# A change to a kernel

A Trainium2 kernel in Tile for eight cores. Each change is traced through the code before it is run; then its result is given, and at the end why.

## The inputs

From the reference program:

~~~python
kernel_name = 'mk_recurrent_d1_jaxref_r4_c70a21'
~~~

The reference program's inputs, by name, type and shape, before any split over the cores:

~~~text
L0_attn_x: bfloat16 [4, 1024, 256]
L0_attn_W_q: bfloat16 [256, 256]
L0_attn_W_k: bfloat16 [256, 256]
L0_attn_W_v: bfloat16 [256, 256]
L0_attn_W_o: bfloat16 [256, 256]
L0_ffn_wqkv: bfloat16 [2, 256, 1536]
L0_ffn_q_scale: bfloat16 [2, 64]
L0_ffn_k_scale: bfloat16 [2, 64]
L0_ffn_wo: bfloat16 [2, 512, 256]
L0_ffn_ln_g: bfloat16 [2, 256]
L0_ffn_ln_b: bfloat16 [2, 256]
L0_ffn_w1: bfloat16 [2, 256, 1364]
L0_ffn_b1: bfloat16 [2, 1364]
L0_ffn_w2: bfloat16 [2, 682, 256]
L0_ffn_b2: bfloat16 [2, 256]
~~~

## The kernel

This version passes the check below.

~~~python
import contextlib
import ml_dtypes
import numpy as np
from concourse import bass, mybir
from concourse.kernels.custom_comms.operand import DstId, remote_transfer
from concourse.kernels.custom_comms.subchip_allgather import plan
from concourse.libnrt import TRN2_NUM_CORES_PER_NODE, PhysicalAddress, get_dma_mask_from_physical, logical_to_physical_core_id
BF = mybir.dt.bfloat16
F32 = mybir.dt.float32
AF = mybir.ActivationFunctionType
ALU = mybir.AluOpType
ENG = mybir.EngineType
GROUPS = [list(range(8))]
HID = 682
LN_EPS = 1e-5
DH = 64
FILLS = [[0, 2, 2, 1, 1, 1, 3, 4, 4, 2, 2, 1], [1, 2, 1, 1, 1, 1, 3, 3, 2, 1, 1, 1]]
T = [slice(256, 512), slice(0, 256)]
ORDER = (2, 3, 0, 1)
SEGS = [[(1, 0, 2, 0), (3, 2, 2, 256)], [(0, 0, 1, 0), (2, 1, 2, 128), (4, 3, 1, 384)]]
def input_shard_spec():
    return {
        "L0_attn_x": (("core_a", "core_b"), None, None),
        "L0_attn_W_q": ("hbm", None),
        "L0_attn_W_k": ("hbm", None),
        "L0_attn_W_v": ("hbm", None),
    }
def _tables():
    half = np.arange(0, DH, 2, dtype=np.float64)
    inv = 1.0 / 10000.0 ** (half / DH)
    t = np.arange(-128, 512, dtype=np.float64)
    fr = t[:, None] * inv[None, :]
    base = (half + 0.4 * DH) / (1.4 * DH)
    sc = base[None, :] ** ((t[:, None] - 192.0) / 64.0)
    cos, sin = np.cos(fr), np.sin(fr)
    cols = [(cos * sc).T[:, 128:], (sin * sc).T[:, 128:], (cos / sc).T, (sin / sc).T]
    return np.concatenate(cols, 1).astype(ml_dtypes.bfloat16)
def _consts():
    out = np.zeros((128, 512), np.float32)
    p = np.arange(128)
    out[:, 0:128] = np.eye(128)
    out[:, 128:256] = np.eye(128) - 1.0 / 256.0
    out[:, 256:384] = np.where(p[None, :] > p[:, None], -1e30, 0.0)
    out[:, 384:512] = p[:, None] // 32 == p[None, :] // 32
    return out.astype(ml_dtypes.bfloat16)
def gather(tc, every, fin, halves):
    NODE = TRN2_NUM_CORES_PER_NODE
    same = plan(2, 0) == plan(2, 1)
    with tc.collective(replica_groups=GROUPS, shared_outs=[every[:]], sems=2, alternate_barrier_sems=True) as cc:
        for i in halves:
            for arm in tc.SwitchCoreId([ENG.Pool], n=NODE if same else 4 * NODE):
                node = arm.node_id_4 & 1
                first = arm.logical % NODE // 8 * 8
                cores = [logical_to_physical_core_id(first + r, node, trn_type="TRN2") for r in range(8)]
                me = arm.logical % 8
                pa = PhysicalAddress.from_phys(cores[0])
                masks = [get_dma_mask_from_physical(c, cores[0]) for c in cores]
                for n in range(2):
                    if n == i:
                        cc.remote_dma_fused([remote_transfer(dst_ids=[DstId(rid=pa.rid, pnc=pa.pnc)], dma_engine_mask=masks[me], remote_sem=cc.sems[i].sem, src=fin[:, i, :], dst=every[:, i, me, :])])
                    if i == 1 and me == 0:
                        cc.wait_inc(cc.sems[n], sum(m.bit_count() for m in masks), acquire=[every[:, n]])
def chunk(c):
    return (c * 128, 128 if c < 5 else 42)
def kernel(tc, ins, outs):
    nc = tc.nc
    sel_np = np.zeros((8, 128, 2), np.float32)
    sel_np[1::2, :, 0] = 1.0
    consts = (nc.inline_tensor(sel_np.reshape(8 * 128, 2), name="sel_tab"), nc.inline_tensor(_tables(), name="rot_tab"), nc.inline_tensor(_consts(), name="cst_tab"))
    pids = (nc.vector.partition_id(), nc.sync.partition_id())
    with tc.tile_pool(name="chk", bufs=1) as chk:
        unsafe = program(tc, ins, outs, consts, pids, chk)
        with tc.If(unsafe != 0):
            program(tc, ins, outs, consts, pids, None)
def program(tc, ins, outs, consts, pids, chk):
    nc = tc.nc
    out = outs[0]
    x = ins["L0_attn_x"]
    mmul = nc.tensor.matmul
    sel_d, tab_d, cst_d = consts
    pid_v, pid_s = pids
    exact = chk is None
    if not exact:
        rcs = chk.tile([128, 128], F32, name="rcs")
        rok = chk.tile([128, 128], F32, name="rok")
        cnt = chk.tile([128, 1], F32, name="cnt")
        cntb = chk.tile([128, 1], BF, name="cntb")
        cnts = chk.tile([128, 8, 1], BF, name="cnts")
        bad = chk.tile([1, 8], F32, name="bad")
        badi = chk.tile([1, 1], mybir.dt.int32, name="badi")
    with contextlib.ExitStack() as ctx:
        E = ctx.enter_context
        cst = E(tc.tile_pool(name="cst", bufs=1))
        wk = E(tc.tile_pool(name="wk", bufs=2))
        psS = E(tc.psum_pool(name="psS", bufs=3))
        psA = E(tc.psum_pool(name="psA", bufs=1))
        psM = E(tc.psum_pool(name="psM", bufs=1))
        E(tc.manual_schedule(engines={ENG.Activation, ENG.DVE, ENG.PE, ENG.Pool}))
        def mm():
            return psM.tile([128, 512], F32, name="mm", tag="mm")
        def mmb():
            return psM.tile([128, 1024], BF, name="mmb", tag="mm")
        def S2():
            return psS.tile([128, 2, 512], F32, name="S2", tag="S2")
        def S2b():
            return psS.tile([128, 2, 1024], BF, name="S2b", tag="S2")
        def rsqrt(dst, src, bias):
            nc.scalar.activation(dst, src, AF.Ln, bias=bias)
            nc.scalar.activation(dst, dst, AF.Exp, scale=-0.5)
        nc.scalar.preload_act_table_set("natural_log_exp_and_others")
        wsrc = cst.tile([128, 512], BF, name="wsrc")
        nc.gpsimd.memset(wsrc[:], 0.5)
        def pre(p, n):
            for _ in range(n):
                mmul(p, wsrc[:, 0:128], wsrc[:], start=True, stop=True)
        hv = pid_v % 2
        half = cst.tile([128, 1], BF, name="half")
        nc.vector.tensor_copy(half[:], wsrc[:, bass.ds(hv * 256, 1)])
        epsc = cst.tile([128, 1], F32, name="epsc")
        nc.gpsimd.memset(epsc[:], LN_EPS)
        tiny = cst.tile([128, 1], F32, name="tiny")
        nc.gpsimd.memset(tiny[:], 1e-30)
        xs = cst.tile([128, 8, 256], BF, name="xs")
        xv = x.rearrange("b (n p) d -> p (b n) d", p=128)
        for i in range(4):
            (nc.sync if i % 2 == 0 else nc.scalar).dma_start(out=xs[:, 2 * i : 2 * i + 2, :], in_=xv[:, 2 * i : 2 * i + 2, :])
        cons = cst.tile([128, 512], BF, name="cons")
        nc.sync.dma_start(out=cons[:], in_=cst_d[:, :])
        ident, cen, negM, heads = cons[:, 0:128], cons[:, 128:256], cons[:, 256:384], cons[:, 384:512]
        wA = {}
        for n in ("q", "k", "v"):
            wA[n] = cst.tile([128, 256], BF, name="wA" + n)
            nc.scalar.dma_start(out=wA[n][:], in_=ins["L0_attn_W_" + n][:, :])
        wrot = [cst.tile([128, 2, 2, 2, 8, 32], BF, name=f"wrot{l}", tag="wrot") for l in range(2)]
        wqkv = [cst.tile([128, 2, 1536], BF, name=f"wqkv{l}", tag="wqkv") for l in range(2)]
        wo = [cst.tile([128, 4, 256], BF, name=f"wo{l}") for l in range(2)]
        w1 = [cst.tile([128, 2, 2 * HID], BF, name=f"w1{l}") for l in range(2)]
        w2 = [cst.tile([128, 6, 256], BF, name=f"w2{l}") for l in range(2)]
        rowt = cst.tile([33, 4 * 256 + 2 * HID], BF, name="rowt")
        rows = [rowt[0:1, :], rowt[32:33, :]]
        qks = [cst.tile([128, 128], BF, name=f"qks{l}") for l in range(2)]
        tab = cst.tile([128, 2304], BF, name="tab")
        tabq = [cst.tile([128, 2, 2, 512], BF, name=f"tabq{l}", tag="tabq") for l in range(2)]
        tabk = [cst.tile([128, 2, 2, 640], BF, name=f"tabk{l}", tag="tabk") for l in range(2)]
        woA = cst.tile([128, 2, 256], BF, name="woA")
        sel = cst.tile([128, 2], F32, name="sel")
        def load_qkv(l, eng):
            eng.dma_start(out=qks[l][:, 0:64], in_=ins["L0_ffn_q_scale"][l : l + 1, :].to_broadcast([128, 64]))
            eng.dma_start(out=qks[l][:, 64:128], in_=ins["L0_ffn_k_scale"][l : l + 1, :].to_broadcast([128, 64]))
            if l == 0:
                for i in range(4):
                    eng.dma_start(out=tab[32 * i : 32 * i + 32, :], in_=tab_d[:, :])
            eng.dma_start(out=wqkv[l][:], in_=ins["L0_ffn_wqkv"][l].rearrange("(k p) n -> p k n", p=128))
        def load_rest(l, eng):
            eng.dma_start(out=wo[l][:], in_=ins["L0_ffn_wo"][l].rearrange("(k p) n -> p k n", p=128))
            eng.dma_start(out=rows[l][:, 0:256], in_=ins["L0_ffn_ln_g"][l : l + 1, :])
            eng.dma_start(out=rows[l][:, 256:512], in_=ins["L0_ffn_ln_b"][l : l + 1, :])
            eng.dma_start(out=rows[l][:, 512:768], in_=ins["L0_ffn_b2"][l : l + 1, :])
            eng.dma_start(out=rows[l][:, 1024 : 1024 + 2 * HID], in_=ins["L0_ffn_b1"][l : l + 1, :])
            eng.dma_start(out=w1[l][:], in_=ins["L0_ffn_w1"][l].rearrange("(k p) n -> p k n", p=128))
            eng.dma_start(out=w2[l][:, 0:5, :], in_=ins["L0_ffn_w2"][l, 0:640].rearrange("(k p) n -> p k n", p=128))
            eng.dma_start(out=w2[l][0:42, 5, :], in_=ins["L0_ffn_w2"][l, 640:682])
        load_qkv(0, nc.sync)
        nc.sync.dma_start(out=sel[:], in_=sel_d[bass.ds(pid_s * 128, 128), :])
        load_rest(0, nc.sync)
        nc.sync.dma_start(out=woA[:], in_=ins["L0_attn_W_o"].rearrange("(k p) n -> p k n", p=128))
        load_rest(1, nc.sync)
        load_qkv(1, nc.sync)
        WT = {n: cst.tile([128, 2, 2, 4, 32], BF, name="WT" + n) for n in ("q", "k")}
        for n in ("q", "k"):
            nc.gpsimd.memset(WT[n][:], 0.0)
        xnT = cst.tile([128, 2, 129 + 1024], BF, name="xnT")
        nc.gpsimd.memset(xnT[:, :, 0:129], 0.0)
        VA = cst.tile([128, 8, 8, 17], BF, name="VA")
        nc.gpsimd.memset(VA[:, :, :, 16:17], 1.0)
        ones = cst.tile([128, 64], BF, name="ones")
        nc.gpsimd.memset(ones[:], 1.0)
        zrow = cst.tile([33, 128], BF, name="zrow")
        nc.gpsimd.memset(zrow[:], 0.0)
        inv256 = cst.tile([128, 128], BF, name="inv256")
        nc.gpsimd.memset(inv256[:], 1.0 / 256.0)
        ncen = cst.tile([128, 128], BF, name="ncen")
        nc.gpsimd.memset(ncen[:], -1.0 / 256.0)
        WTv = cst.tile([128, 2, 128], BF, name="WTv")
        QT = cst.tile([128, 2, 1024], BF, name="QT")
        KT = cst.tile([128, 2, 1024], BF, name="KT")
        KM = cst.tile([128, 4, 2, 1024], BF, name="KM", tag="KM")
        for i in range(2):
            nc.gpsimd.memset(KM[:].bitcast(F32)[:, :, :, 256 * i : 256 * i + 256], 0.0)
        woT = cst.tile([128, 3, 256], BF, name="woT")
        oA = cst.tile([128, 8, 2, 4, 16], BF, name="oA")
        oP = cst.tile([128, 512], BF, name="oP")
        def k_apart(half):
            for j in range(4):
                r, t = slice(32 * j, 32 * j + 32), slice(512 * half, 512 * half + 512)
                nc.gpsimd.tensor_copy(KM[r, j, :, t], KT[r, :, t])
        def a_prep():
            pt = S2b()
            for i, n in enumerate(("k", "q", "v")):
                for k in range(2):
                    nc.tensor.transpose(pt[:, 0, 256 * i + 128 * k : 256 * i + 128 * k + 128], wA[n][:, 128 * k : 128 * k + 128], ident)
            for i, n in enumerate(("k", "q", "v")):
                for k in range(2):
                    v = pt[:, 0, 256 * i + 128 * k : 256 * i + 128 * k + 128]
                    if n == "v":
                        nc.scalar.copy(out=WTv[:, k, :], in_=v)
                    else:
                        nc.scalar.copy(out=WT[n][:, k, :, :, 0:16], in_=v.rearrange("p (g h d) -> p g h d", g=2, h=4))
        def a_qkv():
            half = 0
            tok = slice(129 + 512 * half, 129 + 512 * half + 512)
            for n, dst in (("k", KT), ("q", QT)):
                S = S2()
                for g in range(2):
                    for k in range(2):
                        mmul(S[:, g, :], WT[n][:, k, g].rearrange("p a b -> p (a b)"), xnT[:, k, tok], start=(k == 0), stop=(k == 1))
                nc.scalar.copy(out=dst[:, :, 512 * half : 512 * half + 512], in_=S[:])
                if n == "k":
                    k_apart(0)
            yield
            p = mm()
            for b in range(4):
                for k in range(2):
                    mmul(p[:, 128 * b : 128 * b + 128], xnT[:, k, 129 + 512 * half + 128 * b : 257 + 512 * half + 128 * b], WTv[:, k, :], start=(k == 0), stop=(k == 1))
            nc.scalar.copy(out=VA[:, 4 * half : 4 * half + 4, :, 0:16], in_=p[:].rearrange("p (n h d) -> p n h d", n=4, h=8))
        def a_qkv1():
            tok = slice(641, 1153)
            for n, dst in (("k", KT), ("q", QT)):
                S = S2()
                for g in range(2):
                    for k in range(2):
                        mmul(S[:, g, :], WT[n][:, k, g].rearrange("p a b -> p (a b)"), xnT[:, k, tok], start=(k == 0), stop=(k == 1))
                nc.scalar.copy(out=dst[:, :, 512:1024], in_=S[:])
                if n == "k":
                    k_apart(1)
                yield
            p = S2()[:, 0, :]
            for b in range(4):
                for k in range(2):
                    mmul(p[:, 128 * b : 128 * b + 128], xnT[:, k, 641 + 128 * b : 769 + 128 * b], WTv[:, k, :], start=(k == 0), stop=(k == 1))
            nc.scalar.copy(out=VA[:, 4:8, :, 0:16], in_=p.rearrange("p (n h d) -> p n h d", n=4, h=8))
        def a_units(depth):
            pend = []
            def group(qh, g):
                acc, nk = [], 4 * qh + 4
                def pv(kb, hp, P):
                    if not acc:
                        acc.append(psA.tile([128, 4, 4, 17], F32, name="acc", tag="acc"))
                    for j in range(2):
                        jj = 2 * hp + j
                        for q in range(max(0, kb - 4 * qh), 4):
                            mmul(acc[0][:, q, jj, :], P[:, j, 128 * q : 128 * q + 128], VA[:, kb, 4 * g + jj, :], start=(kb == 0 and jj == 0 and q == 0), stop=(kb == nk - 1 and jj == 3 and q == 3))
                    if (kb, hp) == (nk - 1, 1):
                        u0 = 64 + 32 * qh + 16 * g
                        rc = wk.tile([128, 16], F32, name="rcA") if exact else rcs[:, u0 : u0 + 16]
                        rc = rc[:, 0:16].rearrange("p (a b) -> p a b", a=4)
                        nc.vector.reciprocal(rc.unsqueeze(3), acc[0][:, :, :, 16:17])
                        nc.vector.tensor_tensor(oA[:, 4 * qh : 4 * qh + 4, g], acc[0][:, :, :, 0:16], rc.unsqueeze(3).to_broadcast([128, 4, 4, 16]), op=ALU.mult)
                return pv
            for qh in range(2):
                for g in range(2):
                    nk = 4 * qh + 4
                    pv = group(qh, g)
                    if exact:
                        nmA = wk.tile([128, 4, 4], BF, name="nmA")
                        for q in range(4):
                            n = 128 * (4 * qh + q + 1)
                            for jj in range(4):
                                r = slice(32 * jj, 32 * jj + 32)
                                S = S2()
                                lhs = QT[r, g, 512 * qh + 128 * q : 512 * qh + 128 * q + 128]
                                for b in range((n + 511) // 512):
                                    w = min(512, n - 512 * b)
                                    last = n <= 512 * b + 512
                                    mmul(S[:, b, 0:w], lhs, KT[r, g, 512 * b : 512 * b + w], start=True, stop=not last)
                                    if last:
                                        mmul(S[:, b, w - 128 : w], ident, negM, start=False, stop=True)
                                mx = wk.tile([128, 1], F32, name="mx")
                                nc.vector.tensor_reduce(mx[:], S[:].rearrange("p a b -> p (a b)")[:, 0:n], axis=mybir.AxisListType.X, op=ALU.max)
                                nc.vector.tensor_scalar(nmA[:, q, jj : jj + 1], mx[:], -1.0, None, op0=ALU.mult)
                    for kb in range(nk):
                        q0 = max(0, (kb - 4 * qh) * 128)
                        for hp in range(2):
                            S = S2()
                            for j in range(2):
                                jj = 2 * hp + j
                                mmul(S[:, j, q0:512], KM[:, jj, g, 128 * kb : 128 * kb + 128], QT[:, g, 512 * qh + q0 : 512 * qh + 512], start=True, stop=not exact)
                                for q in range(q0 // 128, 4) if exact else ():
                                    mmul(S[:, j, 128 * q : 128 * q + 128], nmA[:, q, jj : jj + 1].to_broadcast([128, 128]), ident, start=False, stop=(q == 3))
                            P = wk.tile([128, 2, 512], BF, name="PA", bufs=depth + 2)
                            nc.scalar.activation(P[:, :, q0:512], S[:, :, q0:512], AF.Exp, scale=0.25)
                            if kb >= 4 * qh:
                                v = P[:, :, q0 : q0 + 128]
                                nc.gpsimd.affine_select(v, v, pattern=[[0, 2], [1, 128]], base=0, channel_multiplier=-1, compare_op=ALU.is_ge, fill=0.0)
                            pend.append((pv, kb, hp, P))
                            if len(pend) > depth:
                                f, *a = pend.pop(0)
                                f(*a)
                            yield
            for f, *a in pend:
                f(*a)
        mv8 = cst.tile([128, 8, 2], F32, name="mv8")
        nm8 = cst.tile([128, 8], F32, name="nm8")
        rs8 = cst.tile([128, 8], F32, name="rs8")
        xn8 = cst.tile([128, 8, 256], BF, name="xn8", tag="h")
        def ln_stats(i):
            st = wk.tile([128, 6], F32, name="st")
            nc.vector.bn_stats(st[:], xs[:, i, :])
            nc.vector.bn_aggr(mv8[:, i, :], st[:])
        def ln_rs(g):
            rs = rs8[:, 4 * g : 4 * g + 4]
            rsqrt(rs, mv8[:, 4 * g : 4 * g + 4, 1], epsc[:])
            nc.vector.scalar_tensor_tensor(nm8[:, 4 * g : 4 * g + 4], mv8[:, 4 * g : 4 * g + 4, 0], -1.0, rs, op0=ALU.mult, op1=ALU.mult)
        def ln_xn(i, act):
            if act:
                nc.scalar.activation(xn8[:, i, :], xs[:, i, :], AF.Identity, scale=rs8[:, i : i + 1], bias=nm8[:, i : i + 1])
            else:
                nc.vector.tensor_scalar(xn8[:, i, :], xs[:, i, :], mv8[:, i, 0:1], rs8[:, i : i + 1], op0=ALU.subtract, op1=ALU.mult)
        def ln_tr(g, act, n):
            pt = S2b()
            for i in range(4 * g, 4 * g + 4):
                for k in range(2):
                    c = 512 * k + 128 * (i - 4 * g)
                    nc.tensor.transpose(pt[:, 0, c : c + 128], xn8[:, i, k * 128 : k * 128 + 128], ident)
            o, v = xnT[:, :, 129 + g * 512 : 641 + g * 512], pt[:, 0, :].rearrange("p (k t) -> p k t", k=2)
            if act:
                nc.scalar.copy(out=o, in_=v)
            else:
                nc.vector.tensor_copy(o, v)
            pre(S2()[:, 0, :], n)
        qc = [cst.tile([128, 4], F32, name=f"qc{l}") for l in range(2)]
        gb = [cst.tile([128, 6], F32, name=f"gb{l}") for l in range(2)]
        b1c = [cst.tile([128, 12], F32, name=f"b1c{l}") for l in range(2)]
        def prep_rot(l):
            wv = wqkv[l][:, :, 0:1024].rearrange("p k (i h s d) -> p k i h s d", i=2, h=8, s=2)
            for r in range(2):
                for k in range(2):
                    nc.gpsimd.tensor_copy(wrot[l][:, k, :, r], wv[:, k, :, :, r])
        def prep_scales(l):
            pc = mm()
            for i in range(4):
                for j in range(4):
                    mmul(pc[32 * j : 32 * j + 32, i : i + 1], qks[l][0:1, 32 * i : 32 * i + 32], ones[0:1, 0:1], start=True, stop=True, tile_position=(0, 32 * j))
            nc.vector.tensor_copy(qc[l][:], pc[:, 0:4])
        def prep_tab(l):
            for i, t in enumerate((tabq[l], tabk[l])):
                n = 512 + 128 * i
                for cs in range(2):
                    for r in range(2):
                        nc.vector.tensor_scalar(t[:, cs, r, :], tab[:, 1024 * i + n * cs : 1024 * i + n * cs + n], qc[l][:, 2 * i + r : 2 * i + r + 1], None, op0=ALU.mult)
                    yield
        def prep_ffn(l):
            o1 = ones[32 * l : 32 * l + 1, 0:1]
            S = mm()
            pc, pb = S[:, 0:6], S[:, 16:28]
            for j in range(3):
                for k in range(2):
                    mmul(pc[:, 2 * j + k : 2 * j + k + 1], rows[l][:, 256 * j + 128 * k : 256 * j + 128 * k + 128], o1, start=True, stop=True)
            nc.vector.tensor_copy(gb[l][:], pc[:, 0:6])
            lnb = wk.tile([128, 2], BF, name="lnb")
            nc.vector.tensor_copy(lnb[:], pc[:, 2:4])
            yield
            mmul(pb[:, 0:12], zrow[32 * l : 32 * l + 1, :], zrow[32 * l : 32 * l + 1, 0:12], start=True, stop=False)
            cols = [(part, c, *chunk(c)) for part in range(2) for c in range(6)]
            for part, c, s, w in cols:
                mmul(pb[0:w, 6 * part + c : 6 * part + c + 1], rows[l][:, 1024 + part * HID + s : 1024 + part * HID + s + w], o1, start=False, stop=False)
            for part, c, s, w in sorted(cols, key=lambda a: a[3]):
                for k in range(2):
                    mmul(pb[0:w, 6 * part + c : 6 * part + c + 1], w1[l][:, k, part * HID + s : part * HID + s + w], lnb[:, k : k + 1], start=False, stop=(part == 1 and c == 4 and k == 1))
            nc.vector.tensor_copy(b1c[l][:], pb[:, 0:12])
        def pair_exchange(recv, send):
            NODE = TRN2_NUM_CORES_PER_NODE
            same = plan(2, 0) == plan(2, 1)
            with tc.collective(replica_groups=GROUPS, shared_outs=[recv], sems=1, alternate_barrier_sems=True) as cc:
                for arm in tc.SwitchCoreId([ENG.Pool], n=NODE if same else 4 * NODE):
                    me = arm.logical % NODE
                    peer = logical_to_physical_core_id(me ^ 1, arm.node_id_4 & 1, trn_type="TRN2")
                    mask = get_dma_mask_from_physical(arm.pa.phys, peer)
                    pa = PhysicalAddress.from_phys(peer)
                    cc.remote_dma_fused([remote_transfer(dst_ids=[DstId(rid=pa.rid, pnc=pa.pnc)], dma_engine_mask=mask, remote_sem=cc.sems[0].sem, src=send(me % 2), dst=recv)])
                cc.wait_inc(cc.sems[0], 16, acquire=[recv])
        class Unit:
            def __init__(self, l, xin, qkT, i, G, n_pre=0):
                self.l, self.i = l, i
                self.own = own = G < 2
                self.n = n = 512 if own else 256
                self.q = qkT[:, i, G, :, 128:640] if own else qkT[:, 1, :, :, 0:128]
                self.tt = wk.tile([128, 2, 2, 512], BF, name="tt", bufs=2)
                self.sq = wk.tile([128, 2, 512], BF, name="sq", bufs=2)
                self.sb = wk.tile([128, 2, 512], BF, name="sb", bufs=3)
                self.S = S2()
                pre(self.S[:, 0, :], n_pre)
                for g, k in ((G, 0), (G, 1)) if own else ((0, 0), (0, 1), (1, 0), (1, 1)):
                    for r in range(2):
                        o = self.S[:, r, :] if own else self.S[:, r, 128 * g : 128 * g + 128]
                        w = wrot[l][:, k, i, r, 4 * g : 4 * g + 4].rearrange("p h d -> p (h d)")
                        mmul(o, w, xin[:, k, 129 - k : 641 - k] if own else xin[:, k, 1 - k : 129 - k], start=(k == 0), stop=(k == 1))
            def copy(self):
                nc.scalar.copy(out=self.sb[:, :, 0 : self.n], in_=self.S[:, :, 0 : self.n])
            def squares(self):
                b = self.sb[:, :, 0 : self.n]
                nc.vector.tensor_tensor(self.sq[:, :, 0 : self.n], b, b, op=ALU.mult)
            def products(self):
                if self.own:
                    t = tabk[self.l][:, :, :, 128:640] if self.i else tabq[self.l][:]
                    nc.vector.tensor_tensor(self.tt[:], self.sb[:].unsqueeze(1).to_broadcast([128, 2, 2, 512]), t, op=ALU.mult)
                    return
                b = self.sb[:, :, 0:256].rearrange("p r (c t) -> p r c t", c=2)
                for cs in range(2):
                    o = self.tt[:, cs, :, 0:256].rearrange("p r (c t) -> p r c t", c=2)
                    nc.vector.tensor_tensor(o, b, tabk[self.l][:, cs, :, 0:128].unsqueeze(2).to_broadcast([128, 2, 2, 128]), op=ALU.mult)
            def adds(self, eng):
                v = lambda cs, r: self.tt[:, cs, r, 0 : self.n] if self.own else self.tt[:, cs, r, 0 : self.n].rearrange("p (c t) -> p c t", c=2)
                o = lambda r: self.q[:, r] if self.own else self.q[:, :, r]
                eng.tensor_tensor(o(0), v(0, 0), v(1, 1), op=ALU.subtract)
                eng.tensor_tensor(o(1), v(0, 1), v(1, 0), op=ALU.add)
            def sums(self):
                self.ps = mm()
                for r in range(2):
                    mmul(self.ps[:, 0 : self.n], heads, self.sq[:, r, 0 : self.n], start=(r == 0), stop=(r == 1))
            def inv(self):
                self.ri = wk.tile([128, 512], F32, name="ri", bufs=3)
                ln = wk.tile([128, 512], F32, name="lnr", bufs=1)
                nc.scalar.activation(ln[:, 0 : self.n], self.ps[:, 0 : self.n], AF.Ln, bias=tiny[:])
                nc.scalar.activation(self.ri[:, 0 : self.n], ln[:, 0 : self.n], AF.Exp, scale=-0.5)
            def scale(self):
                w = self.n if self.own else 128
                for g in range(self.n // w):
                    q = self.q if self.own else self.q[:, g]
                    ri = self.ri[:, w * g : w * g + w].unsqueeze(1).to_broadcast([128, 2, w])
                    nc.vector.scalar_tensor_tensor(q, ri, 1e12, q, op0=ALU.min, op1=ALU.mult)
        def b_v(l, xin, vt, b, n, copy, n_pre=0):
            S = S2()
            pre(S[:, 0, :], n_pre)
            for i in range(n):
                c0 = (b + i) * 128 + 1
                for k in range(2):
                    mmul(S[:, i, :], xin[:, k, c0 - k : c0 - k + 128], wqkv[l][:, k, 1024:1536], start=(k == 0), stop=(k == 1))
            copy(vt[:, b : b + n, :, 0:64], S[:, 0:n].rearrange("p n (a b) -> p n a b", a=8))
        if exact:
            nmB = cst.tile([128, 8, 5, 1], BF, name="nmB")
            hal = cst.tile([128, 1], BF, name="hal")
            nc.vector.tensor_scalar(hal[:], sel[:, 0:1], 1.0, 1e30, op0=ALU.subtract, op1=ALU.mult)
        def b_max(qkT, G):
            for j in range(4):
                p = slice(32 * j, 32 * j + 32)
                S = S2()
                for w in range(4):
                    o = S[:, w // 2, 256 * (w % 2) : 256 * (w % 2) + 256]
                    for r in range(2):
                        mmul(o, qkT[p, 0, G, r, 128 + 128 * w : 256 + 128 * w], qkT[p, 1, G, r, 128 * w : 128 * w + 256], start=(r == 0 and w % 2 == 0), stop=False, tile_position=(32 * j, 0))
                    if w == 0:
                        mmul(o[:, 0:128], ident, hal[:].to_broadcast([128, 128]), start=False, stop=False)
                    mmul(o[:, 0:128], negM, ident, start=False, stop=False)
                    mmul(o[:, 128:256], ident, negM, start=False, stop=(w % 2 == 1))
                mx = wk.tile([128, 4], F32, name="mxB")
                nc.vector.tensor_reduce(mx[:].rearrange("p (a b) -> p a b", a=2), S[:].rearrange("p a (b c) -> p a b c", b=2), axis=mybir.AxisListType.X, op=ALU.max)
                nc.vector.tensor_scalar(nmB[:, 4 * G + j, 0:4, 0], mx[:], -1.0, None, op0=ALU.mult)
                nc.vector.tensor_tensor(nmB[:, 4 * G + j, 4], nmB[:, 4 * G + j, 0], hal[:], op=ALU.add)
        def b_score(qkT, G, t, n):
            if exact and t == 0:
                b_max(qkT, G)
            S = [S2(), S2()]
            pre(S[0][:, 0, :], n)
            for kb, w, n, c in SEGS[t]:
                for r in range(2):
                    for j in range(4):
                        p = slice(32 * j, 32 * j + 32)
                        mmul(S[j // 2][:, j % 2, c : c + 128 * n], qkT[p, 1, G, r, kb * 128 : kb * 128 + 128], qkT[p, 0, G, r, 128 + w * 128 : 128 + (w + n) * 128], start=(c == 0 and r == 0), stop=False, tile_position=(32 * j, 0))
            Ps = []
            for a in range(2):
                for j in range(2):
                    for i in range(4) if exact else ():
                        m = nmB[:, 4 * G + 2 * a + j, 4 if t == 1 and i == 0 else i]
                        mmul(S[a][:, j, 128 * i : 128 * i + 128], m.to_broadcast([128, 128]), ident, start=False, stop=False)
                    mmul(S[a][:, j, :].rearrange("p (a b) -> p a b", a=4)[:, t::2, :], negM, ident.unsqueeze(1).to_broadcast([128, 2, 128]), start=False, stop=True)
                P = wk.tile([128, 2, 4, 128], BF, name="P", bufs=6)
                nc.scalar.activation(P[:].rearrange("p a b c -> p a (b c)"), S[a][:], AF.Exp, scale=8.0)
                v = P[:, :, 1 - t :: 2, :]
                nc.gpsimd.affine_select(v, v, pattern=[[0, 2], [0, 2], [-1, 128]], base=0, channel_multiplier=1, compare_op=ALU.is_ge, fill=0.0)
                Ps.append(P)
            return Ps
        def b_pv(l, vt, hp, Ps):
            oN = wk.tile([128, 4, 2, 64], BF, name="oN", bufs=3)
            num = S2()
            for j in range(2):
                nv = num[:, j, 0:260].rearrange("p (w d) -> p w d", w=4)
                for t in range(2):
                    for kb, w, n, c in SEGS[t]:
                        for i in range(n):
                            mmul(nv[:, w + i, :], Ps[t][:, j, c // 128 + i, :], vt[:, kb, 2 * hp + j, :], start=(t == 0 and c + i == 0), stop=(t == 1 and c + 128 * i == 384))
            nv = num[:, :, 0:260].rearrange("p j (w d) -> p j w d", w=4)
            u0 = 32 * l + 8 * hp
            rc = wk.tile([128, 8], F32, name="rc") if exact else rcs[:, u0 : u0 + 8]
            rc = rc[:, 0:8].rearrange("p (a b) -> p a b", a=2)
            nc.vector.reciprocal(rc.unsqueeze(3), nv[:, :, :, 64:65])
            nc.vector.tensor_tensor(oN[:].rearrange("p w j d -> p j w d"), nv[:, :, :, 0:64], rc.unsqueeze(3).to_broadcast([128, 2, 4, 64]), op=ALU.mult)
            return oN
        def b_tr(oT, hp, oN):
            pt = mmb()
            for w in range(4):
                nc.tensor.transpose(pt[:, 128 * w : 128 * w + 128], oN[:, w].rearrange("p a b -> p (a b)"), ident)
            nc.vector.tensor_copy(oT[:, hp, :], pt[:, 0:512])
        def b_layer(l, xin, x1, qkT, vt, oT, fills, side):
            nc.gpsimd.tensor_copy(vt[:, 1:5, :, 64:65], ones[:, 0:32].rearrange("p (a b c) -> p a b c", a=4, b=8))
            nc.gpsimd.tensor_copy(vt[:, 0, :, 64:65], sel[:, 0:1].unsqueeze(1).to_broadcast([128, 8, 1]))
            U = lambda i, G, n=0: Unit(l, xin, qkT, i, G, n)
            Ps, oN = {}, {}
            def score(G, t, k):
                for a, P in enumerate(b_score(qkT, G, t, k)):
                    Ps.setdefault(2 * G + a, []).append(P)
            def work(u, eng=None):
                u.products()
                u.adds(eng or nc.vector)
            def step():
                fill(next(fills))
            q0 = U(0, 0)
            q0.copy()
            q0.squares()
            step()
            k0 = U(1, 0)
            k0.copy()
            next(side, None)
            q0.sums()
            work(q0)
            q0.inv()
            k0.squares()
            h = U(1, 2)
            next(side, None)
            k0.sums()
            work(k0)
            h.copy()
            k0.inv()
            q0.scale()
            h.squares()
            step()
            q1 = U(0, 1)
            next(side, None)
            h.sums()
            work(h)
            q1.copy()
            h.inv()
            k0.scale()
            q1.squares()
            step()
            next(side, None)
            k1 = U(1, 1)
            q1.sums()
            work(q1)
            h.scale()
            k1.copy()
            q1.inv()
            k1.squares()
            score(0, 0, 0)
            b_v(l, xin, vt, 1, 2, nc.scalar.copy)
            next(side, None)
            k1.sums()
            work(k1)
            q1.scale()
            k1.inv()
            step()
            k1.scale()
            next(side, None)
            step()
            b_v(l, xin, vt, 3, 2, nc.vector.tensor_copy)
            score(0, 1, 0)
            step()
            b_v(l, xin, vt, 0, 1, nc.scalar.copy)
            step()
            score(1, 0, 0)
            fill(1)
            oN[0] = b_pv(l, vt, 0, Ps[0])
            step()
            score(1, 1, 0)
            fill(1)
            oN[1] = b_pv(l, vt, 1, Ps[1])
            b_tr(oT, 0, oN[0])
            step()
            if l == 0:
                prep_scales(1)
                for _ in prep_tab(1):
                    pass
            b_tr(oT, 1, oN[1])
            step()
            oN[2] = b_pv(l, vt, 2, Ps[2])
            step()
            oN[3] = b_pv(l, vt, 3, Ps[3])
            b_tr(oT, 2, oN[2])
            step()
            S = S2()
            for hp in range(4):
                if hp == 2:
                    b_tr(oT, 3, oN[3])
                for dc in (1, 0):
                    mmul(S[:, dc, :], wo[l][:, hp, dc * 128 : dc * 128 + 128], oT[:, hp, :], start=(hp == 0), stop=(hp == 3))
            for a, n in ((255, 257), (0, 255)):
                for dc in (1, 0):
                    nc.vector.tensor_tensor(x1[:, dc, 1 + a : 1 + a + n], S[:, dc, a : a + n], xin[:, dc, 129 + a : 129 + a + n], op=ALU.add)
        def edge(x1, ev):
            pair_exchange(ev[:], lambda h: x1[:, 1, 511:513])
            nc.vector.tensor_scalar(x1[:, 1, 0:1], ev[:, 1:2], sel[:, 0:1], None, op0=ALU.mult)
        def b_ln(l, x1, side):
            prep = prep_ffn(l)
            h = cst.tile([128, 2, 512], BF, name="h", tag="h")
            X = [S2(), S2()]
            sq = wk.tile([128, 2, 512], BF, name="lsq", tag="sq", bufs=2)
            rstd = wk.tile([128, 512], F32, name="rstd", tag="lnr", bufs=1)
            for i, t in enumerate(T):
                for c in range(2):
                    for k in range(2):
                        mmul(X[i][:, 0, 256 * c : 256 * c + 256], cen if k == c else ncen[:], x1[:, k, 1 - k + t.start : 1 - k + t.stop], start=(k == 0), stop=(k == 1))
            for i in range(2):
                nc.scalar.activation(sq[:, i], X[i][:, 0, :], AF.Square)
            next(side, None)
            next(prep)
            for i in range(2):
                for c in range(2):
                    mmul(X[i][:, 1, 0:256], inv256[:], sq[:, i, 256 * c : 256 * c + 256], start=(c == 0), stop=(c == 1))
            for i, t in enumerate(T):
                rsqrt(rstd[:, t], X[i][:, 1, 0:256], epsc[:])
            nc.scalar.preload_act_table_set("gelu_and_others")
            next(side, None)
            for i, t in enumerate(T):
                for c in range(2):
                    nc.vector.scalar_tensor_tensor(h[:, c, t], X[i][:, 0, 256 * c : 256 * c + 256], gb[l][:, c : c + 1], rstd[:, t], op0=ALU.mult, op1=ALU.mult)
            next(prep, None)
            next(side, None)
            return h
        def b_ffn(l, h, down, between):
            hid = cst.tile([128, 6, 512], BF, name="hid", tag="hid")
            prev = None
            for n in range(6):
                i, c0 = n // 3, 2 * (n % 3)
                S = S2()
                for j in range(2):
                    s, w = chunk(c0 + j)
                    for part in (1, 0):
                        for k in range(2):
                            mmul(S[0:w, j, 256 * part : 256 * part + 256], w1[l][:, k, part * HID + s : part * HID + s + w], h[:, k, T[i]], start=(k == 0), stop=(k == 1))
                g = wk.tile([128, 2, 256], BF, name="g", bufs=2)
                for j in range(2):
                    w = chunk(c0 + j)[1]
                    nc.scalar.activation(g[0:w, j], S[0:w, j, 256:512], AF.Gelu, bias=b1c[l][0:w, 6 + c0 + j : 7 + c0 + j])
                for j in range(2):
                    c = c0 + j
                    w = chunk(c)[1]
                    nc.vector.scalar_tensor_tensor(hid[0:w, c, T[i]], S[0:w, j, 0:256], b1c[l][0:w, c : c + 1], g[0:w, j], op0=ALU.add, op1=ALU.mult)
                between(n)
                if prev:
                    down(hid, *prev)
                    down(hid, prev[0], prev[1] + 1)
                    if prev[1] == 4:
                        yield prev[0]
                prev = (i, c0)
            down(hid, 1, 4)
            down(hid, 1, 5)
            yield 1
        ua = a_units(3)
        def fill(n):
            for _ in range(n):
                next(ua, None)
        xB = cst.tile([128, 2, 641], BF, name="xB")
        x1a = cst.tile([128, 2, 513], BF, name="x1a")
        x1b = cst.tile([128, 2, 513], BF, name="x1b")
        x2 = cst.tile([128, 2, 641], BF, name="x2")
        ev = [cst.tile([128, 2], BF, name=f"ev{l}") for l in range(2)]
        hr = cst.tile([128, 2, 129], BF, name="hr")
        hm = cst.tile([128, 2, 129], BF, name="hm")
        def attn_tiles(l):
            return (cst.tile([128, 2, 2, 2, 640], BF, name=f"qkT{l}", tag="qkT"), cst.tile([128, 5, 8, 65], BF, name=f"vt{l}", tag="vt"),
                    cst.tile([128, 4, 512], BF, name=f"oT{l}", tag="oT"))
        pre(S2()[:, 0, :], 8)
        for i in range(4):
            ln_stats(i)
        ln_rs(0)
        a_prep()
        pre(S2()[:, 0, :], 8)
        ln_stats(4)
        for i in range(4):
            ln_xn(i, i % 2)
        for i in range(5, 8):
            ln_stats(i)
        ln_tr(0, True, 3)
        ln_rs(1)
        for i in range(4, 8):
            ln_xn(i, i % 2)
        prep_rot(0)
        prep_scales(0)
        for _ in prep_tab(0):
            pass
        qkv0, qkv1 = a_qkv(), a_qkv1()
        next(qkv0)
        ln_tr(1, False, 0)
        next(qkv0, None)
        nc.vector.tensor_copy(xB[:], xnT[:, :, bass.ds(hv * 512, 641)])
        qkT, vt, oT = attn_tiles(0)
        b_layer(0, xB, x1a, qkT, vt, oT, iter(FILLS[0]), qkv1)
        edge(x1a, ev[0])
        fill(1)
        prep_rot(1)
        xo = cst.tile([128, 4, 256], BF, name="xo")
        wsel = cst.tile([128, 2, 256], BF, name="wsel")
        def side0():
            fill(1)
            yield
            nc.vector.tensor_copy(xo[:], xs[:, bass.ds(hv * 4, 4), :])
            pt = S2b()[:, 0, :]
            for e in range(2):
                for k in range(2):
                    nc.tensor.transpose(pt[:, 256 * k + 128 * e : 256 * k + 128 * e + 128], woA[:, e, 128 * k : 128 * k + 128], ident)
            nc.vector.tensor_copy(woT[:, 0:2, :], pt[:, 0:512].rearrange("p (k d) -> p k d", k=2))
            yield
            nc.vector.tensor_copy(woT[:, 2, :], woT[:, 0, :])
            nc.vector.tensor_copy(wsel[:], woT[:, bass.ds(hv, 2), :])
        h = b_ln(0, x1a, side0())
        dn = []
        def down0(hid, i, c):
            if c == 0:
                dn.append(S2()[:, 0, :] if i else mm())
            s, w = chunk(c)
            for dc in range(2):
                mmul(dn[i][:, 256 * dc : 256 * dc + 256], w2[0][0:w, c, dc * 128 : dc * 128 + 128], hid[0:w, c, T[i]], start=(c == 0 and dc == 0), stop=(c == 5 and dc == 1))
        def res(i, o, a):
            for dc in range(2):
                nc.vector.scalar_tensor_tensor(o[:, dc], dn[i][:, 256 * dc + a : 256 * dc + 256], gb[0][:, 4 + dc : 5 + dc], x1a[:, dc, 1 + T[i].start + a : 1 + T[i].stop], op0=ALU.add, op1=ALU.add)
        for i in b_ffn(0, h, down0, lambda n: None):
            if i == 0:
                res(0, hm, 127)
                pair_exchange(hr[:].rearrange("p a b -> p (a b)"), lambda h: hm[:].rearrange("p a b -> p (a b)"))
            else:
                nc.scalar.preload_act_table_set("natural_log_exp_and_others")
                fill(1)
            res(i, x2[:, :, 129 + T[i].start : 129 + T[i].stop], 0)
        nc.vector.tensor_scalar(x2[:, :, 0:129], hr[:], sel[:, 0:1], None, op0=ALU.mult)
        qkT, vt, oT = attn_tiles(1)
        b_layer(1, x2, x1b, qkT, vt, oT, iter(FILLS[1]), iter(()))
        edge(x1b, ev[1])
        oAf = oA[:].rearrange("p n g h d -> p (n g h d)")
        every = cst.tile([128, 2, 8, 512], BF, name="every", tag="KM")
        fin = cst.tile([128, 2, 512], BF, name="fin")
        ov = out.rearrange("b (h n p) d -> p n (b h) d", h=2, n=4, p=128)
        oO = cst.tile([128, 512], BF, name="oO")
        sA = cst.tile([128, 2, 512], BF, name="sA")
        oS = cst.tile([128, 2, 512], BF, name="oS")
        yt = []
        def side1():
            y_start(0, 0)
            fill(48)
            pair_exchange(oP[:], lambda h: oAf[:, 512 * (1 - h) : 1024 - 512 * h])
            if not exact:
                nc.gpsimd.memset(every[:].bitcast(F32), 0.0)
            nc.vector.tensor_copy(oO[:], oAf[:, bass.ds(hv * 512, 512)])
            yield
            y_start(0, 1)
            pt.append(psA.tile([128, 2, 512], BF, name="oT", tag="acc"))
            tr(0, oO)
            yield
            tr(1, oP)
            for e in range(2):
                nc.scalar.copy(out=oS[:, e], in_=pt[0][:, e])
        def y_start(i, j):
            if j == 0:
                yt.append(mm() if i else S2()[:, 0, :])
            b = ORDER[2 * i + j]
            y = yt[i][:, 256 * j : 256 * j + 256]
            mmul(y, ones[32:33, 0:1].to_broadcast([1, 128]), rows[1][:, 512:768], start=(j == 0), stop=False)
            for k in range(2):
                mmul(y[:, 128 * k : 128 * k + 128], x1b[:, k, 1 + 128 * b : 129 + 128 * b], ident, start=False, stop=False)
        pt = []
        def tr(e, src):
            for b in range(4):
                nc.tensor.transpose(pt[0][:, e, 128 * b : 128 * b + 128], src[:, 128 * b : 128 * b + 128], ident)
        def between(n):
            if n == 2:
                y_start(1, 0)
                y_start(1, 1)
            if n in (1, 2):
                S = psA.tile([128, 512], F32, name="sA", tag="acc")
                for j in range(2):
                    b = ORDER[2 * n - 2 + j]
                    for e in range(2):
                        mmul(S[:, 256 * j : 256 * j + 256], oS[:, e, 128 * b : 128 * b + 128], wsel[:, e, :], start=(e == 0), stop=(e == 1))
                nc.scalar.activation(sA[:, n - 1], S[:], AF.Copy, scale=0.5)
            if n == 4 and not exact:
                S = psA.tile([128, 512], F32, name="bad", tag="acc")
                mmul(S[0:1, 0:8], ones[:, 0:1], cnts[:].rearrange("p a b -> p (a b)"), start=True, stop=True)
                nc.vector.tensor_scalar(bad[:], S[0:1, 0:8], float(128 * 128), None, op0=ALU.not_equal)
                with nc.allow_low_precision("counts of at most 8"):
                    nc.vector.tensor_reduce(badi[:], bad[:], axis=mybir.AxisListType.X, op=ALU.add)
        h = b_ln(1, x1b, side1())
        if not exact:
            nc.vector.tensor_scalar(rok[:], rcs[:], 1e-26, None, op0=ALU.is_ge)
            nc.vector.scalar_tensor_tensor(rok[:], rcs[:], 1e17, rok[:], op0=ALU.is_le, op1=ALU.mult)
            nc.vector.tensor_reduce(cnt[:], rok[:], axis=mybir.AxisListType.X, op=ALU.add)
            nc.vector.tensor_copy(cntb[:], cnt[:])
            with tc.collective(replica_groups=GROUPS, shared_outs=[cnts[:]], sems=1) as cc:
                cc.remote_dma_broadcast_einops(cnts[:], cntb[:], remote_sem=cc.sems[0], repeat="R p f -> S p R f")
                cc.wait_inc(cc.sems[0], 16, acquire=[cnts[:]])
        def down1(hid, i, c):
            s, w = chunk(c)
            for j in range(2):
                b = ORDER[2 * i + j]
                mmul(yt[i][:, 256 * j : 256 * j + 256], hid[0:w, c, 128 * b : 128 * b + 128], w2[1][0:w, c, :], start=False, stop=(c == 5 and j == 1))
        def halves():
            for i in b_ffn(1, h, down1, between):
                th = wk.tile([128, 512], F32, name="th", bufs=1)
                nc.scalar.activation(th[:], yt[i][:], AF.Tanh, scale=0.5)
                gg = wk.tile([128, 512], BF, name="gg")
                nc.vector.scalar_tensor_tensor(gg[:], th[:], 1.0, yt[i][:], op0=ALU.add, op1=ALU.mult)
                nc.vector.tensor_tensor(gg[:], gg[:], sA[:, i], op=ALU.mult)
                b = ORDER[2 * i]
                nc.vector.tensor_tensor(fin[:, i], gg[:], xo[:, b : b + 2, :].rearrange("p a b -> p (a b)"), op=ALU.add)
                yield i
        def store(i):
            for j in range(2):
                (nc.scalar if i and j else nc.sync).dma_start(out=ov[:, ORDER[2 * i + j]], in_=every[:, i, :, 256 * j : 256 * j + 256])
        if exact:
            with tc.collective(replica_groups=GROUPS, shared_outs=[every[:]], sems=2) as cc:
                for i in halves():
                    cc.remote_dma_broadcast_einops(every[:, i], fin[:, i, :], remote_sem=cc.sems[i], repeat="R p f -> S p R f")
                for i in range(2):
                    cc.wait_inc(cc.sems[i], 16, acquire=[every[:, i]])
                    store(i)
            return None
        gather(tc, every, fin, halves())
        for i in range(2):
            store(i)
        return nc.values_load(badi[:], min_val=0, max_val=8)
~~~

## The check

Each version is built for the chip and then run in the instruction-level simulator with its race detector on. The run must end, and the outputs must be finite and agree with the reference within bounds. A version can fail by a data race, a semaphore race, a deadlock, NaN or inf, wrong values, a read of memory that it has not written, or a refusal by the build. The simulator fills memory that was never written with NaN and refuses most reads of bytes that still belong to an earlier tile. Tile gives a tile its slot at its first write; tiles of one tag take their slots in the order in which the code first writes them, while other ready work may be reordered; a deadlock over slots is found when the kernel is built.

## Change 1, to the kernel above

~~~diff
--- before.py
+++ after.py
@@ -14,7 +14,7 @@
 HID = 682
 LN_EPS = 1e-5
 DH = 64
-FILLS = [[0, 2, 2, 1, 1, 1, 3, 4, 4, 2, 2, 1], [1, 2, 1, 1, 1, 1, 3, 3, 2, 1, 1, 1]]
+FILLS = [[0, 2, 2, 1, 1, 1, 3, 4, 4, 2, 2, 1], [1, 2, 1, 1, 1, 1, 2, 3, 2, 1, 1, 1]]
 T = [slice(256, 512), slice(0, 256)]
 ORDER = (2, 3, 0, 1)
 SEGS = [[(1, 0, 2, 0), (3, 2, 2, 256)], [(0, 0, 1, 0), (2, 1, 2, 128), (4, 3, 1, 384)]]
~~~

### Trace

1. The diff has one hunk. `FILLS[1][6]` goes from 3 to 2, so the seventh `step()` of `b_layer(1, ...)` runs two attention units instead of three. It touches the `ua` generator, and through it tag `S2` (psS, 3 slots of two banks), tag `acc`, tag `PA` and the reads of `QT`, `KM`, `VA`. No shape, semaphore or name changes.

2. Is the list still long enough? `b_layer` calls `step()` after q0.squares, h.squares, q1.squares, k1.inv, k1.scale, score(0,1), b_v(0,1), pv 0, b_tr 0, b_tr 1, pv 2 and b_tr 2. That makes 12 calls, and the list keeps 12 entries, so `next(fills)` never runs dry.

3. How many units does `a_units` hold? It yields once per (qh, g, kb, hp). For qh=0, nk=4, giving 2·4·2 = 16. For qh=1, nk=8, giving 2·8·2 = 32. The total is 48 yields. A 49th `next` runs only `for f, *a in pend: f(*a)`, the three pending pv calls. The exact version has the same 48.

4. How many are consumed before `side1`? Layer 0: the list sums to 0+2+2+1+1+1+3+4+4+2+2+1 = 23, plus two explicit `fill(1)` = 25. After `edge(x1a, ...)` there is one (26), in `side0` one (27), and at i=1 of the layer 0 FFN one (28). Layer 1 previously: 1+2+1+1+1+1+3+3+2+1+1+1 = 18, plus two = 20, reaching exactly 48. Now 17+2 = 19, reaching 47. One unit, the last (qh=1, g=1, kb=7, hp=1), is left over.

5. Is the leftover computed at all? `side1` runs `fill(48)`, which takes the 48th unit and then the flush. `oA` is therefore complete in code order before `pair_exchange(oP[:], ...)`. Nothing would be lost in values; the question moves to where that unit's `S2()` lands.

6. Which S2 tiles are live there? In `b_ln(1, ...)`, `X = [S2(), S2()]` is first written by the `cen`/`ncen` matmuls before the first `next(side, None)`. That call enters `side1`, whose first line `y_start(0, 0)` does `yt.append(mm() if i else S2()[:, 0, :])` and writes it at once with the `rows[1][:, 512:768]` matmul. That makes X[0], X[1] and yt[0], three tiles for `psS` with `bufs=3`.

7. Can any of the three be free when the 48th unit writes its `S = S2()`? X[0] and X[1] are still to be written by `mmul(X[i][:, 1, 0:256], inv256[:], ...)`, read by `rsqrt(rstd[:, t], X[i][:, 1, 0:256], ...)`, and read by the `h` scalar_tensor_tensor. All of these come in code after the first `next(side, None)` returns. yt[0] accumulates through `y_start(0, 1)` and `down1`, and is last read in `halves()`. None is released before `fill(48)`.

8. Could PE run the `inv256` matmuls first? The scope is `tc.manual_schedule(engines={ENG.Activation, ENG.DVE, ENG.PE, ENG.Pool})`, so PE keeps the order written, and the Trainium skill's TensorE page says matmuls start and complete in program order. The unit's `mmul(S[:, j, q0:512], KM[...], ...)` stands ahead of `inv256` on PE. It waits for a slot whose release needs `inv256`, which waits behind it. The cycle closes.

9. Does the version before the change escape this? There `fill(48)` met only the flush: `pv` writes the already held `acc` tile and takes no S2. That agrees with the exact total of 48 in step 4. The `fill(1)` in `side0` also sits between X's matmuls, but no yt is live there, so a third slot remains.

10. Remaining places. After the shortened step 7, `score(1, 0, 0)` and later S2 users rotate with one tile fewer, which closes without harm. `PA` has depth+2 = 5 buffers and the unit order is unchanged. The next user of `acc` is the `oT` tile in `side1` after the flush, so that order holds. No PSUM space changes: 6+1+1 banks as before.

11. The one fault is a slot deadlock on tag `S2`: X[0], X[1] and yt[0] hold all three slots when the leftover score unit asks for a fourth ahead of PE work that would free X. It does not depend on timing and appears in both the fast and exact programs. The forecast is a deadlock, found when the kernel is built.

Verdict before the run: it deadlocks (chance of passing: 4 in 100).

### Result

The version deadlocked.

~~~text
concourse.bass_interp.DeadlockException: Deadlock detected!
Tile S2_2381 (needed by I-2382, InstMatmult from kernel.py::287) is waiting for a slot of tag 'S2' (without tag= or offset=, a tile's tag is its name) of pool 'psS' (bufs=3); all of that tag's slots are held by S2_2363, S2_2364, S2_2377.
If the tiles on a line above must be live at the same time, raise bufs= for their tag or give some of them another tag.
Core 0, ins I-2383, InstMatmult from kernel.py::287 deadlocked waiting for instruction I-2382, InstMatmult from kernel.py::287 to start in instruction I-2383
Core 0, ins I-2385, InstActivation from kernel.py::291 deadlocked waiting for instruction I-2383, InstMatmult from kernel.py::287 to complete in instruction I-2385
Core 0, ins I-2385, InstActivation from kernel.py::291 deadlocked waiting for instruction I-2382, InstMatmult from kernel.py::287 to complete in instruction I-2385
Core 0, ins I-2386, InstTensorScalarAffineSelect from kernel.py::294 deadlocked waiting for instruction I-2385, InstActivation from kernel.py::291 to complete in instruction I-2386
Core 0, ins I-2387, InstMatmult from kernel.py::252 deadlocked waiting for instruction I-2383, InstMatmult from kernel.py::287 to start in instruction I-2387
Core 0, ins I-2388, InstMatmult from kernel.py::252 deadlocked waiting for instruction I-2387, InstMatmult from kernel.py::252 to start in instruction I-2388
Core 0, ins I-2389, InstMatmult from kernel.py::252 deadlocked waiting for instruction I-2387, InstMatmult from kernel.py::252 to start in instruction I-2389
Core 0, ins I-2390, InstMatmult from kernel.py::252 deadlocked waiting for instruction I-2389
~~~

## Trying a fix

Steps 6 to 8 found this fault. S2_2363 and S2_2364 match X[0] and X[1], S2_2377 matches yt[0], and S2_2381, needed by I-2382, is the leftover unit's score tile. A repair must run 48 units before `side1`; the eighth step, next in line, can take the displaced one.

~~~diff
--- before.py
+++ after.py
@@ -15,5 +15,5 @@
 LN_EPS = 1e-5
 DH = 64
-FILLS = [[0, 2, 2, 1, 1, 1, 3, 4, 4, 2, 2, 1], [1, 2, 1, 1, 1, 1, 2, 3, 2, 1, 1, 1]]
+FILLS = [[0, 2, 2, 1, 1, 1, 3, 4, 4, 2, 2, 1], [1, 2, 1, 1, 1, 1, 2, 4, 2, 1, 1, 1]]
 T = [slice(256, 512), slice(0, 256)]
 ORDER = (2, 3, 0, 1)
~~~

Layer 1 again consumes 18 + 2 = 20 units, so 28 + 20 = 48 are spent before `side1`, whose `fill(48)` then meets only the flush and takes no `S2`. From the eighth step onward the unit count equals the passing version's. The new interleaving spans only `score(1, 0, 0)`, one `fill(1)` and `b_pv` of hp 0, where every tile is released by work written earlier. `PA` and `acc` keep their order, and no space total changes, so the remaining risk is small. Chance of passing: 96 in 100.

The patched version passed the check.

The run confirms that four units in the eighth step close the fault; it was not run on a chip. The seventh step keeps its two units, so the patch cures the fault and gives up only the smaller total for layer 1. The cause's "A repair must run 48 units before `side1`" is too strong: putting `fill(48)` ahead of `y_start(0, 0)` would also leave the last unit a slot, though no run tested that.

## Why change 1 failed

The rule comes from the code, the text of the check and the message: a tile takes its slot at its first write, and `psS` gives tag `S2` three. Where live tiles hold all three, a request for a fourth deadlocks if the work that would free a slot waits behind that request, as the `inv256` matmuls do here on PE. Before the change, the lists and single fills used up all 48 units, so `fill(48)` met only the `pend` flush, which takes no `S2`.

On a chip. The build stops while the instructions are being ordered, so no program exists and nothing reaches a chip.

The trace in hindsight. The forecast was right. Steps 4, 6, 7 and 8 decided it, and they hold: one unit left over, three live `S2` tiles, and a fourth request ahead of the work that frees them.

Step 8 took PE's fixed order from the name `manual_schedule`, which no printed line defines. The message supports it: matmuls I-2387 and I-2388 each wait for an earlier matmul to start. Step 11's claim about the exact program follows from the shared code but was not separately run.

To carry over. When a schedule of fill counts changes, add up all units consumed before the next place where long-lived tiles occupy every slot of the tag, and check that no unit run there requests a tile of that tag ahead of the work that would free a slot.
